# A change to a kernel

A Trainium2 kernel in raw Bass. Each change is traced through the code before it is run; then its result is given, and at the end why.

## The inputs

From the reference program:

~~~python
kernel_name = 'mk_flamingo_gated_d1_seqx_r8_9073a9'
~~~

The reference program's inputs, by name, type and shape:

~~~text
x: float32 [32, 64, 512]
ctx_4096: float32 [32, 64, 512]
g_xattn: float32 [1]
g_ffn: float32 [1]
L0_xattn_Wq: float32 [4096, 512]
L0_xattn_Wk: float32 [1024, 512]
L0_xattn_Wv: float32 [1024, 512]
L0_xattn_Wd: float32 [512, 4096]
L0_ffn_gate_w: float32 [1792, 512]
L0_ffn_gate_su: float32 [1792, 4]
L0_ffn_gate_sv: float32 [4, 512]
L0_ffn_up_w: float32 [1792, 512]
L0_ffn_up_su: float32 [1792, 4]
L0_ffn_up_sv: float32 [4, 512]
L0_ffn_down_w: float32 [512, 1792]
L0_ffn_down_su: float32 [512, 4]
L0_ffn_down_sv: float32 [4, 1792]
~~~

## The kernel

This version passes the check below. Parts that the changes do not touch are left out, as marked.

~~~python
from contextlib import ExitStack
import concourse.bass as bass
from concourse import mybir
F32 = mybir.dt.float32
F32R = mybir.dt.float32r
ALU = mybir.AluOpType
ACT = mybir.ActivationFunctionType
AX = mybir.AxisListType
P = 128
B, S, D = 32, 64, 512
T = B * S
TT = T // P
KC = D // P
HKV, G, DK = 8, 4, 128
C = 256
NCH = T // C
CB = C // S
CT = C // P
NU = HKV * NCH
I = 1792
NJ = I // P
NP = 3 * NJ
R = 4
SCALE = float(DK) ** -0.5
MASKED = -3.0e38
EPS = 1e-5
NB = 2
BT = T // (2 * NB)
NHP = HKV * G // 2
NQ = NB * NHP
NF = NB * NJ
def bass_flamingo_gated_block(nc, x, ctx_t, g_xattn, g_ffn, w1, wq, wd, wf, sf_l, sf_r, out):
    with ExitStack() as es:
        flamingo(nc, es, x, ctx_t, g_xattn, g_ffn, w1, wq, wd, wf, sf_l, sf_r, out)
def flamingo(nc, es, x, ctx_t, g_xattn, g_ffn, w1, wq, wd, wf, sf_l, sf_r, out):
    base = 16512
    def at(kib, name, shape, dt=F32):
        return nc.alloc_sbuf_tensor_at(name, shape, dt, offset=base + int(kib * 1024))
    def sem(name):
        return es.enter_context(nc.semaphore(name))
    def f32(ap):
        return ap.bitcast(F32)
    kd = nc.dram_tensor("k_scratch", [HKV, NCH, P, C], F32).ap()
    vd = nc.dram_tensor("v_scratch", [HKV, NCH, P, CT, DK], F32).ap()
    qd = nc.dram_tensor("q_scratch", [HKV, NCH, P, 2, CB, 2, S], F32).ap()
    ed = nc.dram_tensor("ffn_eff_scratch", [NP, P, D], F32).ap()
# ... lines 47 to 64 left out
    w1_raw = at(23, "w1_raw", [P, 2 * KC * 2, 512])
    wk_hi = at(79, "wk_hi", [P, HKV, KC, DK], F32R)
    wk_lo = at(95, "wk_lo", [P, HKV, KC, DK], F32R)
    c_hi = [at(111, "c_hi0", [P, KC, C], F32R), at(115, "c_hi1", [P, KC, C], F32R)]
    c_lo = [at(119, "c_lo0", [P, KC, C], F32R), at(123, "c_lo1", [P, KC, C], F32R)]
    k_st = at(127, "k_st", [P, HKV, C])
    wv_hi = at(163, "wv_hi", [P, 2, KC, 512], F32R)
    wv_lo = at(179, "wv_lo", [P, 2, KC, 512], F32R)
    v_st = at(195, "v_st", [P, 2, 4, CT, DK])
    c_raw = at(203, "c_raw", [P, KC, C])
    wq_raw = [at(135, "wq_raw0", [P, 2, D]), at(139, "wq_raw1", [P, 2, D])]
    ws = [at(143, "ws0", [P, 4, 2, DK]), at(201, "ws1", [P, 4, 2, DK])]
    wa_hi = [at(147, "wa_hi0", [P, 7, 2, DK], F32R), at(163, "wa_hi1", [P, 7, 2, DK], F32R)]
    wa_lo = [at(154, "wa_lo0", [P, 7, 2, DK], F32R), at(170, "wa_lo1", [P, 7, 2, DK], F32R)]
    q_st = [at(177, "q_st0", [P, 4, CB, 2, S]), at(185, "q_st1", [P, 4, CB, 2, S])]
    s1 = at(193, "s1", [P, BT])
    s5 = at(195, "s5", [P, BT])
    t1 = at(197, "t1", [P, BT])
    t2 = at(199, "t2", [P, BT])
    er_raw = [at(7, "er_raw0", [P, D]), at(205, "er_raw1", [P, D])]
    el_raw = [at(9, "el_raw0", [P, P]), at(207, "el_raw1", [P, P])]
# ... lines 86 to 90 left out
    X = at(23, "X", [P, TT, D])
# ... lines 92 to 118 left out
    bank = [es.enter_context(nc.psum_tensor(f"bank{i}", [P, 512], F32)) for i in range(8)]
# ... lines 120 to 122 left out
    d_ko = [sem(f"d_ko{n}") for n in range(4)]
# ... lines 124 to 141 left out
    a_xt, a_xhi, a_wa, a_s1, a_s5, a_c11 = (sem("a_xt"), sem("a_xhi"), sem("a_wa"), sem("a_s1"), sem("a_s5"),
                                            sem("a_c11"))
    a_lr, a_wd, a_exp, a_pt, a_o, a_xt2 = (sem("a_lr"), sem("a_wd"), sem("a_exp"), sem("a_pt"), sem("a_o"),
                                           sem("a_xt2"))
# ... lines 146 to 150 left out
    v_lr, v_e = sem("v_lr"), sem("v_e")
# ... lines 152 to 156 left out
    E_KV = NP - NQ
    E_FROM = NCH - E_KV // 2
    STATS = {3 * n: 4 + n for n in range(4)}
    APPLY = {3 * n + 1: 4 + n for n in range(4)}
    COLUMNS = {3 * n + 2: 4 + n for n in range(4)}
    X_HI = {3 * n + 3: 4 + n for n in range(4)}
    X_LO = {3 * n + 4: 4 + n for n in range(4)}
    WD_FIRST = range(24, 28)
    def wq_pair(q):
        n = q % NHP
        return n // 2, n % 2
    NWD = NU // 4
    def second(u):
        return u % (NU // 2) // 4, 4 * (u // (NU // 2)) + u % 4
    def last_unit(m):
        return NU // 2 * (m // 4) + NU // 2 - 4 + m % 4
    WD_STEP = {4 * k + 2 + n: (k + 1, (2 * n, 2 * n + 1)) for k in range(NWD - 1) for n in range(2)}
    ROWS1 = {36 + 6 * m: m for m in range(4)}
    COLUMNS1, SUMS1, HI1, LO1 = ({i + n: m for i, m in ROWS1.items()} for n in range(2, 6))
    ROWS2 = {0: 4, 2: 5, 4: 6, 7: 7}
    COLUMNS2 = {i + 2: m for i, m in ROWS2.items()}
    F_FIRST = NU - 3
    def d_buffer(n):
        return 0 if n % 2 == 0 else 1 if n < 9 else 2
    def ffn_tile(n, k):
        return 2 * (4 * (n // NJ) + k % 4) + k // 4
    block = es.enter_context(nc.Block())
    @block.sync
    def _(sp):
        def load_c(c):
            sp.wait_ge(a_chi, c)
            sp.wait_ge(c_split, c)
            sp.dma_start(c_raw[:, :, :], ctx_t[c]).then_inc(d_c, 16)
        def store_k(c):
            for n in range(4):
                sp.wait_ge(a_k, 4 * c + n + 1)
                sp.dma_start(kd[:, c].rearrange("h p t -> p h t")[:, 2 * n:2 * n + 2, :],
                             k_st[:, 2 * n:2 * n + 2, :]).then_inc(d_ko[n], 16)
        def store_v(c):
            for n in range(2):
                if n and c >= E_FROM:
                    load_lr(2 * (c - E_FROM) + 2)
                sp.wait_ge(v_v, 4 * c + 2 * n + 2)
                sp.dma_start(vd[:, c].rearrange("h p t d -> p h (t d)")[:, 4 * n:4 * n + 4, :],
                             v_st[:, n, :, :, :].rearrange("p h t d -> p h (t d)")).then_inc(d_vo[n], 16)
        def load_w1(part):
            i, j = W1_PARTS[part]
            sp.dma_start(w1_raw[:, i:j, :], w1[i:j].rearrange("n p d -> p n d")).then_inc(d_w1[part], 16)
        def load_x(m):
            if m:
                sp.wait_ge(p_xt, 2 * m)
            sp.dma_start(x_st[:, :, :], x[2 * m:2 * m + 2].rearrange("n p d -> p n d")).then_inc(d_x, 16)
        def load_wq(q):
            g, ep = wq_pair(q)
            if q >= 2:
                sp.wait_ge(g_wa, 3 * (q - 1))
            sp.dma_start(wq_raw[q % 2][:, :, :],
                         wq[g][:, ep * 2 * D:(ep + 1) * 2 * D].rearrange("p (e d) -> p e d", e=2)
                         ).then_inc(d_wq[q % 2], 16)
        def load_lr(m):
            if m:
                sp.wait_ge(v_lr, 3 * m)
            if m == E_KV:
                sp.wait_ge(a_chi, NCH)
                sp.wait_ge(c_split, NCH)
            sp.dma_start(el_raw[m >= E_KV][:, :], sf_l[m]).then_inc(d_lr, 16)
            sp.dma_start(er_raw[m >= E_KV][:, :], sf_r[m]).then_inc(d_lr, 16)
        def load_e(m):
            if m:
                sp.wait_ge(v_e, m)
            sp.dma_start(e_raw[:, :], wf[m]).then_inc(d_e, 16)
        def store_e(m):
            sp.wait_ge(v_e, m + 1)
            sp.dma_start(ed[m], e_eff[:, :]).then_inc(d_eo, 16)
        def store_q(q):
# ... lines 232 to 238 left out
        def load_wd(k):
            if k:
                sp.wait_ge(g_wd, 4 * k)
            sp.dma_start(wd_raw[:, :, :], wd[k % HKV].rearrange("p (e d) -> p e d", e=G)).then_inc(d_wd, 16)
# ... lines 243 to 252 left out
        def load_v(u):
            g, c = second(u)
            if u >= 2:
                sp.wait_ge(p_o, u - 1)
            sp.dma_start(v_sb[u % 2][:, :, :], vd[g, c]).then_inc(d_v[u % 2], 16)
# ... lines 258 to 301 left out
        for q in range(NQ):
# ... lines 303 to 312 left out
            if q == NHP + 5:
                sp.wait_ge(v_xlo, 8)
                for n in range(4):
                    sp.wait_ge(d_ko[n], 16 * NCH)
                for n in range(2):
                    sp.wait_ge(d_vo[n], 16 * NCH)
                for u in range(2):
                    load_q_k(u)
                    load_v(u)
        def load_f(n):
            j = n % NJ
            if n:
                sp.wait_ge(g_fw, 3 * n)
            sp.dma_start(f_raw[:, :, :], ed[3 * j:3 * j + 2].rearrange("n p d -> p n d")).then_inc(d_f, 16)
        def load_down(n):
            if n:
                sp.wait_ge(g_dn, n)
            sp.dma_start(dn_raw[:, :], ed[3 * (n % NJ) + 2]).then_inc(d_dn, 16)
        for i in range(NU):
# ... lines 332 to 337 left out
            if i == NU - 8:
                sp.wait_ge(d_eo, 16 * NP)
                for n in range(2):
                    sp.wait_ge(d_qo[n], 16 * NQ // 2)
                load_f(0)
                load_down(0)
# ... lines 344 to 357 left out
    def _(pe):
        def three_pass(to, pairs, start=True, stop=True, onto=False):
            n = 0
            for (ah, al), (bh, bl) in pairs:
                for a, b in ((ah, bh), (ah, bl), (al, bh)):
                    last = pe.matmul(to, a, b, start=(start and n == 0), stop=(stop and n == 3 * len(pairs) - 1),
                                     skip_group_check=onto)
                    n += 1
            return last
        def keys(c):
            p = c % 2
            if c:
                pe.wait_ge(a_chi, c + 1)
                pe.wait_ge(c_split, c + 1)
            for h in range(HKV):
                to = bank[(h // 2) % 2][:, (h % 2) * C:(h % 2 + 1) * C]
                if c == 0:
                    pe.wait_ge(v_wk, h + 1)
                if h % 2 == 0 and not (c == 0 and h < 4):
                    pe.wait_ge(a_k, 4 * c + h // 2 - 1)
                pairs = [((wk_hi[:, h, k, :], wk_lo[:, h, k, :]), (c_hi[p][:, k, :], c_lo[p][:, k, :]))
                         for k in range(KC)]
                if c == 0 and h == 0:
                    pe.wait_ge(v_c0, 1)
                    three_pass(to, pairs[:2], stop=False)
                    pe.wait_ge(c_split, 1)
                    last = three_pass(to, pairs[2:], start=False)
                else:
                    last = three_pass(to, pairs)
                if h % 2:
                    last.then_inc(p_k, 1)
        def values(c):
            p = c % 2
            for n in range(4):
# ... lines 392 to 396 left out
                three_pass(bank[2 + t][:, :],
                           [((c_hi[p][:, k, t * P:(t + 1) * P], c_lo[p][:, k, t * P:(t + 1) * P]),
                             (wv_hi[:, half, k, :], wv_lo[:, half, k, :])) for k in range(KC)]).then_inc(p_v, 1)
                if n == 2 and c >= E_FROM:
                    effective(2 * (c - E_FROM) + 1)
        def columns(m):
            for p in range(2):
                pe.wait_ge(v_xn, 2 * m + p + 1)
                if m:
                    pe.wait_ge(a_xt, 2 * m + p - 1)
                for k in range(KC):
                    last = pe.transpose(bank[4 + p][:, k * P:(k + 1) * P], x_st[:, p, k * P:(k + 1) * P], ident[:, :])
                last.then_inc(p_xt, 1)
        def effective(m):
            pe.wait_ge(v_lr, 3 * (m + 1))
            pe.wait_ge(a_lr, 2 * (m + 1))
            if m:
                pe.wait_ge(v_e, m)
            pe.matmul(bank[7][:, :], el[:, :], er[:, :], start=True, stop=True).then_inc(p_e, 1)
        pe.wait_ge(g_const, 6)
        keys(0)
        keys(1)
        values(0)
        values(1)
        for c in range(2, NCH):
            keys(c)
            if c >= E_FROM:
                effective(2 * (c - E_FROM))
            if 3 <= c <= 6:
                columns(c - 3)
            values(c)
        def product(q, n, to, a, b, onto=False):
            blk, p = q // NHP, q % 2
            three_pass(bank[to][:, :],
                       [((wa_hi[p][:, a, k, :], wa_lo[p][:, a, k, :]),
                         (xc_hi[blk][:, b, k, :], xc_lo[blk][:, b, k, :])) for k in range(2)],
                       start=not onto, onto=onto).then_inc(p_p[n], 1)
        def quad(q):
            pe.wait_ge(a_wa, 3 * (q + 1))
            pe.wait_ge(g_wa, 3 * (q + 1))
            pe.wait_ge(a_xhi, 4 * (q // NHP + 1))
            pe.wait_ge(v_xlo, 4 * (q // NHP + 1))
            if q:
                pe.wait_ge(a_c11, q)
            else:
                pe.wait_ge(a_k, 4 * NCH)
                pe.wait_ge(v_v, 4 * NCH)
            product(q, 1, 0, 0, 0)
            if q:
                pe.wait_ge(v_t2, q)
            product(q, 6, 1, 4, 4)
            if q:
                pe.wait_ge(v_c12, q)
            product(q, 5, 2, 3, 3)
            if q:
                pe.wait_ge(v_c21, q)
            product(q, 4, 3, 2, 6)
            pe.wait_ge(a_s1, q + 1)
            product(q, 2, 0, 1, 1, onto=True)
            pe.wait_ge(v_t1, q + 1)
            product(q, 7, 1, 5, 5, onto=True)
            effective(E_KV + q)
            pe.wait_ge(a_s5, q + 1)
            product(q, 3, 2, 6, 2, onto=True)
            if q in APPLY:
                columns(APPLY[q])
        def scores(u):
            pe.wait_ge(d_q[u % 2], 16 * (u // 2 + 1))
            pe.wait_ge(d_k[u % 2], 16 * (u // 2 + 1))
            if u:
                pe.wait_ge(v_add, u)
            for cb in range(CB):
                for ep in range(2):
                    n = 4 * (cb // 2) + 2 * ep + cb % 2
                    last = pe.matmul(bank[6][:, n * S:(n + 1) * S],
                                     q_sb[u % 2][:, ep, cb, :, :].rearrange("p e s -> p (e s)"),
                                     k_sb[u % 2][:, cb * S:(cb + 1) * S], start=True, stop=True)
            last.then_inc(p_s, 1)
        def prob_transposes(u):
            pe.wait_ge(v_p, u + 1)
            if u:
                pe.wait_ge(a_pt, u)
            else:
                pe.wait_ge(v_e, NP)
            for t in range(CT):
                for ep in range(2):
                    last = pe.transpose(bank[7][:, (2 * t + ep) * P:(2 * t + ep + 1) * P],
                                        prob[:, 4 * t + 2 * ep:4 * t + 2 * ep + 2, :].rearrange("p b k -> p (b k)"),
                                        ident[:, :])
            last.then_inc(p_pt, 1)
        def weighted_values(u):
            pe.wait_ge(a_pt, u + 1)
            pe.wait_ge(d_v[u % 2], 16 * (u // 2 + 1))
            if u:
                pe.wait_ge(v_o, 2 * u)
            else:
                pe.wait_ge(a_xt, 16)
            for t in range(CT):
                for b in range(2):
                    rows = slice(b * S, (b + 1) * S)
                    last = pe.matmul(bank[4 + b][:, t * 256:(t + 1) * 256], v_sb[u % 2][rows, t, :],
                                     pt[rows, t, :], start=True, stop=True)
            last.then_inc(p_o, 1)
        def output(u, t):
            par, ob = (u // 4) % 2, u % 2
            if t == 0:
                pe.wait_ge(a_o, 2 * u + 2)
                pe.wait_ge(v_o, 2 * u + 2)
                pe.wait_ge(g_wd, 4 * (u // 4) + 4)
                pe.wait_ge(a_wd, 4 * (u // 4) + 4)
            if u:
                pe.wait_ge(v_y, 2 * u + t - 1)
            else:
                pe.wait_ge(a_c11, NQ)
                pe.wait_ge(v_t2, NQ)
            three_pass(bank[t if u < NU - 1 else 4 + t][:, :],
                       [((o_hi[ob][:, e, t * P:(t + 1) * P], o_lo[ob][:, e, t * P:(t + 1) * P]),
                         (wd_hi[par][:, e, :], wd_lo[par][:, e, :])) for e in range(G)]).then_inc(p_y, 1)
        def columns2(m, banks):
            for p in range(2):
                pe.wait_ge(g_xn, 2 * m + p + 1)
                for k in range(KC):
                    last = pe.transpose(bank[banks[p]][:, k * P:(k + 1) * P], xn2[:, p, k * P:(k + 1) * P], ident[:, :])
                last.then_inc(p_xt2, 1)
        for q in range(NQ - 1):
            quad(q)
        scores(0)
        quad(NQ - 1)
        for i in range(1, NU + 1):
            if i >= 2:
                output(i - 2, 0)
            if i <= NU:
                prob_transposes(i - 1)
            if i < NU:
                scores(i)
            if i in COLUMNS1:
                if COLUMNS1[i] == 0:
                    pe.wait_ge(v_c12, NQ)
                    pe.wait_ge(v_c21, NQ)
                else:
                    pe.wait_ge(a_xt2, 2 * COLUMNS1[i])
                columns2(COLUMNS1[i], (2, 3))
            if i <= NU:
                weighted_values(i - 1)
            if i >= 2:
                output(i - 2, 1)
        def ffn_product(n, number, to, a, b, onto=False):
            blk = n // NJ
            lo = x2_lo_last[:, :, 0] if blk == 1 and b == 6 else x2_lo[blk][:, :, b]
            three_pass(bank[to][:, :].rearrange("p (s t) -> p s t", s=4),
                       [((wf_hi[:, a, k, :], wf_lo[:, a, k, :]), (x2_hi[blk][:, :, b, k, :], lo[:, :, k, :]))
                        for k in range(2)], start=not onto, onto=onto).then_inc(p_f[number], 1)
        def gate_up(n):
            if n % NJ == 0:
                pe.wait_ge(a_x2hi, 4 * (n // NJ + 1))
                pe.wait_ge(v_x2lo, 4 if n == 0 else 12)
            pe.wait_ge(a_fw, 3 * n + 1)
            pe.wait_ge(g_fw, 3 * n + 1)
            if n:
                pe.wait_ge(v_d, 2 * n - 1)
            else:
                pe.wait_ge(v_y, 2 * (NU - 1))
            ffn_product(n, 1, 0, 0, 0)
            pe.wait_ge(a_fw, 3 * n + 3)
# ... lines 561 to 581 left out
        def down(n):
# ... lines 583 to 586 left out
            if n + 1 in COLUMNS2:
                pe.wait_ge(a_xt2, 2 * COLUMNS2[n + 1] + 2)
            for k in range(8):
                half, cols = k // 4, slice(k % 4 * P, (k % 4 + 1) * P)
                if 8 * n + k >= 4:
                    pe.wait_ge(v_yf, 8 * n + k - 3)
                elif k < 2:
                    pe.wait_ge(v_y, 2 * NU)
                else:
                    pe.wait_ge(v_add if k == 2 else a_pt, NU)
                to = bank[4 + k % 4][:, :]
                pe.matmul(to, d_hi[b][:, half, cols], dn_hi[:, :], start=True, stop=False)
# ... lines 599 to 610 left out
    def _(a):
        def chi(c):
            a.wait_ge(d_c, 16 * (c + 1))
            if c >= 2:
                a.wait_ge(p_v, 4 * (c - 1))
            a.activation(c_hi[c % 2][:, :, :], c_raw[:, :, :], ACT.Copy).then_inc(a_chi, 1)
        def keys_out(c):
            for n in range(4):
                a.wait_ge(p_k, 4 * c + n + 1)
                if c:
                    a.wait_ge(d_ko[n], 16 * c)
                if n == 2 and c >= E_FROM:
                    lr_hi(2 * (c - E_FROM))
                a.activation(k_st[:, 2 * n:2 * n + 2, :], bank[n % 2][:, :].rearrange("p (h t) -> p h t", h=2),
                             ACT.Copy).then_inc(a_k, 1)
        def x_columns(m):
            a.wait_ge(p_xt, 2 * m + 1)
            if m:
                a.wait_ge(v_xlo, m)
            a.activation(xb[:, 1:3, :, :], bank[4][:, :].rearrange("p (n k t) -> p n k t", n=2, k=2),
                         ACT.Copy).then_inc(a_xt, 1)
            a.wait_ge(p_xt, 2 * m + 2)
            a.activation(xb[:, 0:4:3, :, :], bank[5][:, :].rearrange("p (n k t) -> p n k t", n=2, k=2),
                         ACT.Copy).then_inc(a_xt, 1)
        def x_hi(m):
            blk, s = m // 4, m % 4
# ... lines 637 to 639 left out
            if m == 4:
                a.wait_ge(p_k, 4 * NCH)
                a.wait_ge(p_v, 4 * NCH)
            a.activation(xc_hi[blk][:, :, :, s * P:(s + 1) * P].rearrange("p n k t -> p (n k) t"),
                         xb[:, 1:8, :, :].rearrange("p n k t -> p (n k) t"), ACT.Copy).then_inc(a_xhi, 1)
        def left_hi(q):
            p = q % 2
            a.wait_ge(d_wq[p], 16 * (q // 2 + 1))
            if q >= 2:
                a.wait_ge(p_p[3], q - 1)
            if q == 1:
                a.wait_ge(p_v, 4 * NCH)
            a.activation(wa_hi[p][:, 0:2, :, :].rearrange("p n k d -> p (n k d)"), wq_raw[p][:, 0, :],
                         ACT.Copy).then_inc(a_wa, 1)
            a.activation(wa_hi[p][:, 2, :, :].rearrange("p k d -> p (k d)"), wq_raw[p][:, 1, D // 2:],
                         ACT.Copy).then_inc(a_wa, 1)
            a.wait_ge(g_s, 4 * (q + 1))
            a.activation(wa_hi[p][:, 3:7, :, :], ws[p][:, :, :, :], ACT.Copy).then_inc(a_wa, 1)
        def lr_hi(m):
            a.wait_ge(d_lr, 32 * (m + 1))
            if m:
                a.wait_ge(p_e, m)
            a.activation(el[:, :], el_raw[m >= E_KV][:, :], ACT.Copy).then_inc(a_lr, 1)
            a.activation(er[:, :], er_raw[m >= E_KV][:, :], ACT.Copy).then_inc(a_lr, 1)
        def quad(q):
            if q + 1 < NQ:
                left_hi(q + 1)
            a.wait_ge(p_p[1], q + 1)
            if q:
                a.wait_ge(v_t2, q)
            a.activation(s1[:, :], bank[0][:, :], ACT.Copy).then_inc(a_s1, 1)
            lr_hi(E_KV + q)
            a.wait_ge(p_p[5], q + 1)
            if q:
                a.wait_ge(v_c22, q)
            else:
                for n in range(2):
                    a.wait_ge(d_vo[n], 16 * NCH)
            a.activation(s5[:, :], bank[2][:, :], ACT.Copy).then_inc(a_s5, 1)
            if q in COLUMNS:
                x_columns(COLUMNS[q])
            a.wait_ge(p_p[2], q + 1)
            if q >= 2:
                a.wait_ge(d_qo[q % 2], 16 * (q // 2))
            a.activation(q_st[q % 2][:, :, 0:2, 0, :], bank[0][:, :].rearrange("p (n c s) -> p n c s", n=4, c=2),
                         ACT.Copy).then_inc(a_c11, 1)
            if q in X_HI:
                x_hi(X_HI[q])
        def output_hi(k, e):
            if e == 0:
                a.wait_ge(d_wd, 16 * (k + 1))
                if k >= 2:
                    a.wait_ge(p_y, 8 * (k - 1))
                if k == 1:
                    a.wait_ge(p_p[3], NQ)
                    a.wait_ge(v_e, NP)
            a.activation(wd_hi[k % 2][:, e, :], wd_raw[:, e, :], ACT.Copy).then_inc(a_wd, 1)
        def exponentials(u):
            a.wait_ge(v_sub, u + 1)
            a.activation(prob[:, :, :], prob[:, :, :], ACT.Exp, scale=SCALE).then_inc(a_exp, 1)
        def probs_out(u):
            a.wait_ge(p_pt, u + 1)
            if u:
                a.wait_ge(p_o, u)
            a.activation(pt[:, :, :].rearrange("p t k -> p (t k)"), bank[7][:, :], ACT.Copy).then_inc(a_pt, 1)
        def out_hi(u):
            a.wait_ge(p_o, u + 1)
            if u >= 2:
                a.wait_ge(p_y, 2 * u - 2)
            for b in range(2):
                a.activation(o_hi[u % 2][:, :, :].rearrange("p e (t b s) -> p b t e s", t=CT, b=2)[:, b],
                             bank[4 + b][:, :].rearrange("p (t e s) -> p t e s", t=CT, e=G),
                             ACT.Copy).then_inc(a_o, 1)
        def x2_columns(m, banks):
            a.wait_ge(p_xt2, 2 * m + 1)
            if m:
                a.wait_ge(v_x2lo, m if m <= 4 else 2 * m - 4)
            a.activation(xb2[:, 1:3, :, :], bank[banks[0]][:, :].rearrange("p (n k t) -> p n k t", n=2, k=2),
                         ACT.Copy).then_inc(a_xt2, 1)
            a.wait_ge(p_xt2, 2 * m + 2)
            a.activation(xb2[:, 0:4:3, :, :], bank[banks[1]][:, :].rearrange("p (n k t) -> p n k t", n=2, k=2),
                         ACT.Copy).then_inc(a_xt2, 1)
        def x2_hi_of(m):
            blk, s = m // 4, m % 4
            if m < 4:
                a.wait_ge(g_t2, 4 * (m + 1))
            else:
                a.wait_ge(v_x2s, 4 * (m - 3))
            if m == 4:
                a.wait_ge(p_y, 2 * NU)
            if m == 7:
                a.wait_ge(p_yf, 8 * 8)
            a.activation(x2_hi[blk][:, s].rearrange("p n k t -> p (n k) t"),
                         xb2[:, 1:8, :, :].rearrange("p n k t -> p (n k) t"), ACT.Copy).then_inc(a_x2hi, 1)
        def gate_up_hi(n, part):
            if part == 0:
                a.wait_ge(d_f, 16 * (n + 1))
                if n:
                    a.wait_ge(p_f[2], n)
                a.activation(wf_hi[:, 0:2, :, :].rearrange("p n k d -> p (n k d)"), f_raw[:, 0, :],
                             ACT.Copy).then_inc(a_fw, 1)
            if part == 1:
                if n:
                    a.wait_ge(p_f[4], n)
                a.activation(wf_hi[:, 2, :, :].rearrange("p k d -> p (k d)"), f_raw[:, 1, D // 2:],
                             ACT.Copy).then_inc(a_fw, 1)
            if part == 2:
                if n:
                    a.wait_ge(p_f[3], n)
                a.wait_ge(g_fs, 4 * (n + 1))
                a.activation(wf_hi[:, 3:7, :, :], fs[:, :, :, :], ACT.Copy).then_inc(a_fw, 1)
        def down_hi(n):
            a.wait_ge(d_dn, 16 * (n + 1))
            if n:
                a.wait_ge(p_yf, 8 * n)
            a.activation(dn_hi[:, :], dn_raw[:, :], ACT.Copy).then_inc(a_dn, 1)
        def d_hi_of(n, half):
            a.wait_ge(v_m, 2 * n + half + 1)
            if n >= 2:
                a.wait_ge(p_yf, 8 * (n - 1))
            if n == 9:
                a.wait_ge(v_x2lo, 12)
            a.activation(d_hi[d_buffer(n)][:, half, :], bank[2 * half][:, :], ACT.Copy).then_inc(a_d, 1)
        def ffn(n):
            a.wait_ge(p_f[1], n + 1)
            if n:
                a.wait_ge(v_m, 2 * n - 1)
            a.activation(f1[:, :], bank[0][:, :], ACT.Copy).then_inc(a_f1, 1)
            if n in COLUMNS2:
                x2_columns(COLUMNS2[n], (4, 5))
            a.wait_ge(p_f[5], n + 1)
            if n:
                a.wait_ge(v_m, 2 * n)
            a.activation(f5[:, :], bank[2][:, :], ACT.Copy).then_inc(a_f5, 1)
            a.wait_ge(p_f[2], n + 1)
            a.activation(bank[0][:, :], bank[0][:, :], ACT.Silu).then_inc(a_silu, 1)
            if n + 1 < NF:
                gate_up_hi(n + 1, 0)
                gate_up_hi(n + 1, 1)
            if n in COLUMNS2:
                x2_hi_of(COLUMNS2[n])
            d_hi_of(n, 0)
            if n + 1 < NF:
                gate_up_hi(n + 1, 2)
            a.wait_ge(v_f12, n + 1)
            a.activation(bank[2][:, :], bank[2][:, :], ACT.Silu).then_inc(a_silu, 1)
            d_hi_of(n, 1)
            down_hi(n)
        a.wait_ge(d_c0, 16)
        a.activation(c_hi[0][:, :2, :], c_raw[:, :2, :], ACT.Copy).then_inc(a_c0, 1)
        for n in range(HKV):
            if n == 1:
                a.wait_ge(d_c, 16)
                a.activation(c_hi[0][:, 2:, :], c_raw[:, 2:, :], ACT.Copy).then_inc(a_chi, 1)
            a.wait_ge(d_w1[n // 2 + 1 if n else 0], 16)
            a.activation(wk_hi[:, n, :, :].rearrange("p k d -> p (k d)"), w1_raw[:, n, :], ACT.Copy).then_inc(a_w1, 1)
        chi(1)
        keys_out(0)
# ... lines 798 to 801 left out
        for c in range(2, NCH):
            if c + 1 < NCH:
                chi(c + 1)
            keys_out(c)
            if c >= E_FROM:
                lr_hi(2 * (c - E_FROM) + 1)
            if 3 <= c <= 6:
                x_columns(c - 3)
                x_hi(c - 3)
        left_hi(0)
        for q in range(NQ):
            quad(q)
            if q in WD_FIRST:
                if q == WD_FIRST[0]:
                    a.wait_ge(p_p[3], NHP)
                output_hi(0, q - WD_FIRST[0])
        exponentials(0)
        for i in range(1, NU + 1):
            if i <= NU:
                probs_out(i - 1)
                out_hi(i - 1)
            if i < NU:
                exponentials(i)
            if i in COLUMNS1:
                x2_columns(COLUMNS1[i], (2, 3))
            if i in HI1:
                x2_hi_of(HI1[i])
            if i in WD_STEP:
                k, heads = WD_STEP[i]
                for e in heads:
# ... lines 832 to 838 left out
    def _(v):
        def c0_lo(half):
            part = slice(2 * half, 2 * half + 2)
            v.wait_ge(a_chi if half else a_c0, 1)
            v.tensor_tensor(c_lo[0][:, part, :], c_raw[:, part, :], f32(c_hi[0][:, part, :]),
                            ALU.subtract).then_inc(c_split if half else v_c0, 1)
        def values_out(c):
            for n in range(4):
# ... lines 847 to 868 left out
        def stats1(m):
            v.wait_ge(d_x, 16 * (m + 1))
            if m:
                v.wait_ge(v_xn, 2 * m)
            ln_stats(m, lambda p: x_st[:, p, :])
        def apply1(m):
            v.wait_ge(g_pow, m + 1)
            for p in range(2):
                v.tensor_scalar(x_st[:, p, :], x_st[:, p, :], mean[:, p:p + 1], rstd[:, p:p + 1], ALU.subtract,
                                ALU.mult).then_inc(v_xn, 1)
        def x_lo(m):
            blk, s = m // 4, m % 4
            v.wait_ge(a_xhi, m + 1)
            if m == 4:
                v.wait_ge(p_v, 4 * NCH)
                for n in range(4):
                    v.wait_ge(d_ko[n], 16 * NCH)
            cols = slice(s * P, (s + 1) * P)
            v.tensor_tensor(xc_lo[blk][:, :, :, cols].rearrange("p n k t -> p (n k) t"),
                            xb[:, 1:8, :, :].rearrange("p n k t -> p (n k) t"),
                            f32(xc_hi[blk][:, :, :, cols]).rearrange("p n k t -> p (n k) t"),
                            ALU.subtract).then_inc(v_xlo, 1)
        def lr_lo(m):
            v.wait_ge(a_lr, 2 * (m + 1))
            n = m >= E_KV
            for to, raw, part in ((el, el_raw[n], slice(32, 64)), (el, el_raw[n], slice(96, 128)),
                                  (er, er_raw[n], slice(64, 128))):
                v.tensor_tensor(to[part, :], raw[part, :], f32(to[part, :]), ALU.subtract).then_inc(v_lr, 1)
        def effective(m):
            v.wait_ge(p_e, m + 1)
            v.wait_ge(d_e, 16 * (m + 1))
            if m:
                v.wait_ge(d_eo, 16 * m)
            v.tensor_tensor(e_eff[:, :], bank[7][:, :], e_raw[:, :], ALU.mult).then_inc(v_e, 1)
        def quad(q):
            def split(ap):
                return ap.rearrange("p (n c s) -> p n c s", n=4, c=2)
            if q == 0:
                for n in range(2):
                    v.wait_ge(d_vo[n], 16 * NCH)
            else:
                v.wait_ge(v_c12, q)
            v.wait_ge(p_p[6], q + 1)
            v.wait_ge(a_s1, q + 1)
            v.tensor_tensor(t1[:, :], bank[1][:, :], s1[:, :], ALU.add).then_inc(v_t1, 1)
            lr_lo(E_KV + q)
            if q in STATS:
                stats1(STATS[q])
            if q in APPLY:
                apply1(APPLY[q])
            if q in X_LO:
                x_lo(X_LO[q])
            v.wait_ge(p_p[7], q + 1)
            if q:
                v.wait_ge(v_c21, q)
            v.tensor_tensor(t2[:, :], bank[1][:, :], s1[:, :], ALU.add).then_inc(v_t2, 1)
            v.wait_ge(v_t2, q + 1)
            v.wait_ge(a_s5, q + 1)
            if q >= 2:
                v.wait_ge(d_qo[q % 2], 16 * (q // 2))
            to = q_st[q % 2]
            v.tensor_tensor(to[:, :, 2:4, 1, :], split(t2[:, :]), split(s5[:, :]), ALU.add).then_inc(v_c22, 1)
            v.wait_ge(p_p[4], q + 1)
            v.tensor_tensor(to[:, :, 0:2, 1, :], split(t2[:, :]), split(bank[3][:, :]),
                            ALU.subtract).then_inc(v_c21, 1)
            v.wait_ge(p_p[3], q + 1)
            v.tensor_tensor(to[:, :, 2:4, 0, :], split(bank[2][:, :]), split(t1[:, :]), ALU.add).then_inc(v_c12, 1)
            effective(E_KV + q)
        rows = [P, CB * G // 2, S]
        def masked_minus_max(u):
            v.wait_ge(p_s, u + 1)
            if u:
                v.wait_ge(p_pt, u)
            v.tensor_tensor(prob[:, :, :], bank[6][:, :].rearrange("p (n k) -> p n k", k=S),
                            mask[:, :].rearrange("p (o k) -> p o k", o=1).broadcast_to(rows), ALU.add
                            ).then_inc(v_add, 1)
            v.wait_ge(v_add, u + 1)
            v.tensor_reduce(row_max[:, :], prob[:, :, :], AX.X, ALU.max).then_inc(v_max, 1)
            v.wait_ge(v_max, u + 1)
            v.tensor_tensor(prob[:, :, :], prob[:, :, :],
                            row_max[:, :].rearrange("p (n o) -> p n o", o=1).broadcast_to(rows),
                            ALU.subtract).then_inc(v_sub, 1)
        def normalised(u):
            v.wait_ge(a_exp, u + 1)
            v.tensor_reduce(row_sum[:, :], prob[:, :, :], AX.X, ALU.add).then_inc(v_sum, 1)
            v.wait_ge(v_sum, u + 1)
            v.reciprocal(row_inv[:, :], row_sum[:, :]).then_inc(v_inv, 1)
            v.wait_ge(v_inv, u + 1)
            v.tensor_tensor(prob[:, :, :], prob[:, :, :],
                            row_inv[:, :].rearrange("p (n o) -> p n o", o=1).broadcast_to(rows),
                            ALU.mult).then_inc(v_p, 1)
        def out_lo(u):
            if u >= 2:
                v.wait_ge(p_y, 2 * u - 2)
            if u == 1:
                v.wait_ge(d_eo, 16 * NP)
            for b in range(2):
                v.wait_ge(a_o, 2 * u + b + 1)
                lo, hi = (o[:, :, :].rearrange("p e (t b s) -> p b t e s", t=CT, b=2)[:, b]
                          for o in (o_lo[u % 2], o_hi[u % 2]))
                v.tensor_tensor(lo, bank[4 + b][:, :].rearrange("p (t e s) -> p t e s", t=CT, e=G), f32(hi),
                                ALU.subtract).then_inc(v_o, 1)
        def add_to_x(u, t):
            v.wait_ge(p_y, 2 * u + t + 1)
            if u == 0 and t == 0:
                v.wait_ge(d_X, 64)
            to = X[:, CT * second(u)[1] + t, :]
            v.scalar_tensor_tensor(to, bank[t if u < NU - 1 else 4 + t][:, :], tg[:, 0:1], to, ALU.mult, ALU.add).then_inc(v_y, 1)
        def stats2(m):
            v.wait_ge(v_y, 2 * last_unit(m) + 2)
            if m:
                v.wait_ge(g_xn, 2 * m)
            ln_stats(8 + m, lambda p: X[:, 2 * m + p, :])
        def x2_sums(m):
# ... lines 983 to 989 left out
            v.tensor_tensor(xb2[:, 7], xb2[:, 5], xb2[:, 2], ALU.subtract).then_inc(v_x2s, 1)
        def x2_lo_of(m):
            blk, s = m // 4, m % 4
            v.wait_ge(a_x2hi, m + 1)
            for to, part in [(x2_lo[0], slice(0, 7))] if blk == 0 else [(x2_lo[1], slice(0, 6)),
                                                                        (x2_lo_last, slice(6, 7))]:
                v.tensor_tensor(to[:, s].rearrange("p n k t -> p (n k) t"),
                                xb2[:, 1 + part.start:1 + part.stop, :, :].rearrange("p n k t -> p (n k) t"),
                                f32(x2_hi[blk][:, s, part]).rearrange("p n k t -> p (n k) t"),
                                ALU.subtract).then_inc(v_x2lo, 1)
        def ffn_sums(n):
            v.wait_ge(p_f[6], n + 1)
            v.wait_ge(a_f1, n + 1)
            if n:
                v.wait_ge(v_f12, n)
            v.tensor_tensor(ft1[:, :], bank[1][:, :], f1[:, :], ALU.add).then_inc(v_f1, 1)
        def gated(n):
# ... lines 1007 to 1016 left out
            v.tensor_tensor(bank[2][:, :], bank[2][:, :], ft1[:, :], ALU.add).then_inc(v_f12, 1)
        def d_lo_of(n, half):
            v.wait_ge(a_d, 2 * n + half + 1)
            if n >= 2:
                v.wait_ge(p_yf, 8 * (n - 1))
            v.tensor_tensor(d_lo[d_buffer(n)][:, half, :], bank[2 * half][:, :], f32(d_hi[d_buffer(n)][:, half, :]),
                            ALU.subtract).then_inc(v_d, 1)
        def gated_second(n):
            v.wait_ge(a_silu, 2 * n + 2)
            v.wait_ge(g_c22, n + 1)
            v.tensor_tensor(bank[2][:, :], bank[2][:, :], f5[:, :], ALU.mult).then_inc(v_m, 1)
        def add_ffn(n, tiles):
            for k in tiles:
                v.wait_ge(p_yf, 8 * n + k + 1)
                to = X[:, ffn_tile(n, k), :]
                v.scalar_tensor_tensor(to, bank[4 + k % 4][:, :], tg[:, 1:2], to, ALU.mult, ALU.add).then_inc(v_yf, 1)
# ... lines 1033 to 1042 left out
        for n in range(2 * KC):
# ... lines 1044 to 1047 left out
            v.tensor_tensor(wv_lo[:, half, k, :], w1_raw[:, HKV + n, :], f32(wv_hi[:, half, k, :]),
                            ALU.subtract).then_inc(v_wv, 1)
        for c in range(NCH):
            if c >= E_FROM:
                lr_lo(2 * (c - E_FROM))
                effective(2 * (c - E_FROM))
            values_out(c)
            if c >= E_FROM:
                effective(2 * (c - E_FROM) + 1)
            if 3 <= c <= 6:
                x_lo(c - 3)
            if 2 <= c <= 5:
                stats1(c - 2)
                apply1(c - 2)
        for q in range(NQ):
            quad(q)
            if q == NQ - 2:
                masked_minus_max(0)
        v.wait_ge(a_tanh, 1)
        normalised(0)
        for i in range(1, NU + 1):
            if i in ROWS1:
                stats2(ROWS1[i])
            if i >= 2:
                add_to_x(i - 2, 0)
            if i < NU:
                masked_minus_max(i)
            if i <= NU:
                out_lo(i - 1)
            if i < NU:
                normalised(i)
            if i in LO1:
                x2_lo_of(LO1[i])
            if i >= 2:
                add_to_x(i - 2, 1)
        for n in range(NF):
            ffn_sums(n)
            if n in COLUMNS2:
                x2_sums(COLUMNS2[n])
            gated(n)
            if n == 0:
                for t in range(2):
                    add_to_x(NU - 1, t)
            if n >= 2:
                add_ffn(n - 1, range(4))
            if n in COLUMNS2:
                x2_lo_of(COLUMNS2[n])
            d_lo_of(n, 0)
            gated_second(n)
            if n >= 2:
                add_ffn(n - 1, (4, 5))
            d_lo_of(n, 1)
            if n >= 1:
                add_ffn(n - 1, (6, 7) if n >= 2 else range(8))
            if n in ROWS2:
                stats2(ROWS2[n])
        add_ffn(NF - 1, range(8))
    @block.gpsimd
    def _(g):
        g.memset(ident[:, :], 0.0).then_inc(g_const, 1)
        g.memset(mask2[:, :, :], 0.0).then_inc(g_const, 1)
        g.memset(neg_half[:, :], -0.5).then_inc(g_const, 1)
        g.wait_ge(g_const, 3)
# ... lines 1111 to 1114 left out
        def c_lo_of(c):
            g.wait_ge(a_chi, c + 1)
            if c >= 2:
                g.wait_ge(p_v, 4 * (c - 1))
            g.tensor_tensor(c_lo[c % 2][:, :, :], c_raw[:, :, :], f32(c_hi[c % 2][:, :, :]),
                            ALU.subtract).then_inc(c_split, 1)
        def ln_pow(n):
            g.wait_ge(v_eps, n + 1)
            g.tensor_tensor(rstd[:, :], veps[:, :], neg_half[:, :], ALU.pow).then_inc(g_pow, 1)
# ... lines 1124 to 1128 left out
            g.tensor_tensor(xb[:, 5], xb[:, 3], xb[:, 4], ALU.subtract).then_inc(g_t, 1)
            g.wait_ge(g_t, 4 * m + 3)
            g.tensor_tensor(xb[:, 7], xb[:, 5], xb[:, 2], ALU.subtract).then_inc(g_t, 1)
        def left_sums(q):
            p = q % 2
            g.wait_ge(d_wq[p], 16 * (q // 2 + 1))
            if q >= 2:
                g.wait_ge(a_wa, 3 * (q - 1))
            if q == 1:
                g.wait_ge(a_chi, NCH)
                for n in range(2):
                    g.wait_ge(d_vo[n], 16 * NCH)
            a11, a12 = wq_raw[p][:, 0, :D // 2], wq_raw[p][:, 0, D // 2:]
            a21, a22 = wq_raw[p][:, 1, :D // 2], wq_raw[p][:, 1, D // 2:]
            to = [ws[p][:, n, :, :].rearrange("p k d -> p (k d)") for n in range(4)]
            g.tensor_tensor(to[0], a21, a22, ALU.add).then_inc(g_s, 1)
            g.tensor_tensor(to[2], a11, a21, ALU.subtract).then_inc(g_s, 1)
            g.wait_ge(g_s, 4 * q + 1)
            g.tensor_tensor(to[1], to[0], a11, ALU.subtract).then_inc(g_s, 1)
            g.wait_ge(g_s, 4 * q + 3)
            g.tensor_tensor(to[3], a12, to[1], ALU.subtract).then_inc(g_s, 1)
        def left_lo(q):
            p = q % 2
            raws = (wq_raw[p][:, 0, :], wq_raw[p][:, 1, D // 2:], ws[p][:, :, :, :].rearrange("p n k d -> p (n k d)"))
            for n, (part, raw) in enumerate(zip((slice(0, 2), slice(2, 3), slice(3, 7)), raws)):
                g.wait_ge(a_wa, 3 * q + n + 1)
                g.tensor_tensor(wa_lo[p][:, part, :, :].rearrange("p n k d -> p (n k d)"), raw,
                                f32(wa_hi[p][:, part, :, :]).rearrange("p n k d -> p (n k d)"),
                                ALU.subtract).then_inc(g_wa, 1)
        def output_lo(h, e):
            g.wait_ge(a_wd, 4 * h + e + 1)
            g.tensor_tensor(wd_lo[h % 2][:, e, :], wd_raw[:, e, :], f32(wd_hi[h % 2][:, e, :]),
                            ALU.subtract).then_inc(g_wd, 1)
        def apply2(m):
            g.wait_ge(g_pow, 8 + m + 1)
            if m:
                g.wait_ge(p_xt2, 2 * m)
            for p in range(2):
                g.tensor_scalar(xn2[:, p, :], X[:, 2 * m + p, :], mean[:, p:p + 1], rstd[:, p:p + 1], ALU.subtract,
                                ALU.mult).then_inc(g_xn, 1)
# ... lines 1169 to 1197 left out
        def down_lo(n):
            g.wait_ge(a_dn, n + 1)
            g.tensor_tensor(dn_lo[:, :], dn_raw[:, :], f32(dn_hi[:, :]), ALU.subtract).then_inc(g_dn, 1)
        def second_up(n):
            g.wait_ge(v_f2, n + 1)
            g.wait_ge(a_f5, n + 1)
            g.tensor_tensor(f5[:, :], ft2[:, :], f5[:, :], ALU.add).then_inc(g_c22, 1)
# ... lines 1205 to 1258 left out
def kernel(**inputs):
# ... lines 1260 to 1289 left out
    args = [nc.dram_tensor(f"in_{k}", v.shape, F32, kind="ExternalInput").ap() for k, v in arrays.items()]
    out = nc.dram_tensor("out", [TT, P, D], F32, kind="ExternalOutput").ap()
# ... lines 1292 to 1295 left out
~~~

## The check

Each version is built for the chip and then run in the instruction-level simulator with its race detector on. The run must end, and the outputs must be finite and agree with the reference within bounds. A version can fail by a data race, a semaphore race, a deadlock, NaN or inf, wrong values, a read of memory that it has not written, or a refusal by the build. The simulator fills memory that was never written with NaN and refuses most reads of bytes that still belong to an earlier tile. The race detector takes semaphore waits and drains, with what follows from them, as order. Queue order serves between TensorE's matmuls and transposes, except in the row-tile case below; on another engine it does not order a compute instruction's write after an earlier compute instruction's read, whatever the distance. It also counts as data races, when nothing orders them, two engines on one PSUM bank and 32-partition quadrant, reads included; two matmuls from different row tiles of one tiling mode into one bank and quadrant; and two Pool instructions in which different Q7 cores both read or both write the same 16 partitions, the cores being counted from each operand's start partition. A wait on an engine's compute instruction covers its earlier compute instructions. Most reads of SBUF or PSUM bytes last written under another tensor's name are refused, padding included.

## Change 1, to the kernel above

~~~diff
--- before.py
+++ after.py
@@ -73,7 +73,7 @@
     v_st = at(195, "v_st", [P, 2, 4, CT, DK])
     c_raw = at(203, "c_raw", [P, KC, C])
     wq_raw = [at(135, "wq_raw0", [P, 2, D]), at(139, "wq_raw1", [P, 2, D])]
-    ws = [at(143, "ws0", [P, 4, 2, DK]), at(201, "ws1", [P, 4, 2, DK])]
+    ws = [at(143, "ws0", [P, 4, 2, DK]), at(201, "ws1", [P, 4, 2, DK]), at(127, "ws2", [P, 4, 2, DK])]
     wa_hi = [at(147, "wa_hi0", [P, 7, 2, DK], F32R), at(163, "wa_hi1", [P, 7, 2, DK], F32R)]
     wa_lo = [at(154, "wa_lo0", [P, 7, 2, DK], F32R), at(170, "wa_lo1", [P, 7, 2, DK], F32R)]
     q_st = [at(177, "q_st0", [P, 4, CB, 2, S]), at(185, "q_st1", [P, 4, CB, 2, S])]
@@ -412,6 +412,8 @@
             pe.wait_ge(a_lr, 2 * (m + 1))
             if m:
                 pe.wait_ge(v_e, m)
+            if m == NP - 1:
+                pe.wait_ge(a_pt, 1)
             pe.matmul(bank[7][:, :], el[:, :], er[:, :], start=True, stop=True).then_inc(p_e, 1)
         pe.wait_ge(g_const, 6)
         keys(0)
@@ -474,10 +476,12 @@
             last.then_inc(p_s, 1)
         def prob_transposes(u):
             pe.wait_ge(v_p, u + 1)
+            if u == 1:
+                pe.wait_ge(v_e, NP)
             if u:
                 pe.wait_ge(a_pt, u)
             else:
-                pe.wait_ge(v_e, NP)
+                pe.wait_ge(v_e, NP - 1)
             for t in range(CT):
                 for ep in range(2):
                     last = pe.transpose(bank[7][:, (2 * t + ep) * P:(2 * t + ep + 1) * P],
@@ -518,15 +522,17 @@
                 for k in range(KC):
                     last = pe.transpose(bank[banks[p]][:, k * P:(k + 1) * P], xn2[:, p, k * P:(k + 1) * P], ident[:, :])
                 last.then_inc(p_xt2, 1)
-        for q in range(NQ - 1):
+        for q in range(NQ):
+            if q == NQ - 2:
+                scores(0)
+            if q == NQ - 1:
+                prob_transposes(0)
+                scores(1)
+                weighted_values(0)
             quad(q)
-        scores(0)
-        quad(NQ - 1)
-        for i in range(1, NU + 1):
-            if i >= 2:
-                output(i - 2, 0)
-            if i <= NU:
-                prob_transposes(i - 1)
+        for i in range(2, NU + 1):
+            output(i - 2, 0)
+            prob_transposes(i - 1)
             if i < NU:
                 scores(i)
             if i in COLUMNS1:
@@ -536,10 +542,10 @@
                 else:
                     pe.wait_ge(a_xt2, 2 * COLUMNS1[i])
                 columns2(COLUMNS1[i], (2, 3))
-            if i <= NU:
+            if i < NU:
                 weighted_values(i - 1)
-            if i >= 2:
-                output(i - 2, 1)
+            output(i - 2, 1)
+        weighted_values(NU - 1)
         def ffn_product(n, number, to, a, b, onto=False):
             blk = n // NJ
             lo = x2_lo_last[:, :, 0] if blk == 1 and b == 6 else x2_lo[blk][:, :, b]
@@ -619,7 +625,7 @@
                 a.wait_ge(p_k, 4 * c + n + 1)
                 if c:
                     a.wait_ge(d_ko[n], 16 * c)
-                if n == 2 and c >= E_FROM:
+                if n == 1 and c >= E_FROM:
                     lr_hi(2 * (c - E_FROM))
                 a.activation(k_st[:, 2 * n:2 * n + 2, :], bank[n % 2][:, :].rearrange("p (h t) -> p h t", h=2),
                              ACT.Copy).then_inc(a_k, 1)
@@ -654,7 +660,7 @@
             a.activation(wa_hi[p][:, 2, :, :].rearrange("p k d -> p (k d)"), wq_raw[p][:, 1, D // 2:],
                          ACT.Copy).then_inc(a_wa, 1)
             a.wait_ge(g_s, 4 * (q + 1))
-            a.activation(wa_hi[p][:, 3:7, :, :], ws[p][:, :, :, :], ACT.Copy).then_inc(a_wa, 1)
+            a.activation(wa_hi[p][:, 3:7, :, :], ws[2 if q == 1 else p][:, :, :, :], ACT.Copy).then_inc(a_wa, 1)
         def lr_hi(m):
             a.wait_ge(d_lr, 32 * (m + 1))
             if m:
@@ -662,7 +668,10 @@
             a.activation(el[:, :], el_raw[m >= E_KV][:, :], ACT.Copy).then_inc(a_lr, 1)
             a.activation(er[:, :], er_raw[m >= E_KV][:, :], ACT.Copy).then_inc(a_lr, 1)
         def quad(q):
-            if q + 1 < NQ:
+            if q == NQ - 1:
+                probs_out(0)
+                out_hi(0)
+            elif q:
                 left_hi(q + 1)
             a.wait_ge(p_p[1], q + 1)
             if q:
@@ -676,6 +685,10 @@
                 for n in range(2):
                     a.wait_ge(d_vo[n], 16 * NCH)
             a.activation(s5[:, :], bank[2][:, :], ACT.Copy).then_inc(a_s5, 1)
+            if q == 0:
+                left_hi(1)
+            if q >= NQ - 2:
+                exponentials(q - NQ + 2)
             if q in COLUMNS:
                 x_columns(COLUMNS[q])
             a.wait_ge(p_p[2], q + 1)
@@ -776,14 +789,14 @@
             if n + 1 < NF:
                 gate_up_hi(n + 1, 0)
                 gate_up_hi(n + 1, 1)
-            if n in COLUMNS2:
-                x2_hi_of(COLUMNS2[n])
             d_hi_of(n, 0)
             if n + 1 < NF:
                 gate_up_hi(n + 1, 2)
             a.wait_ge(v_f12, n + 1)
             a.activation(bank[2][:, :], bank[2][:, :], ACT.Silu).then_inc(a_silu, 1)
             d_hi_of(n, 1)
+            if n in COLUMNS2:
+                x2_hi_of(COLUMNS2[n])
             down_hi(n)
         a.wait_ge(d_c0, 16)
         a.activation(c_hi[0][:, :2, :], c_raw[:, :2, :], ACT.Copy).then_inc(a_c0, 1)
@@ -815,11 +828,9 @@
                 if q == WD_FIRST[0]:
                     a.wait_ge(p_p[3], NHP)
                 output_hi(0, q - WD_FIRST[0])
-        exponentials(0)
-        for i in range(1, NU + 1):
-            if i <= NU:
-                probs_out(i - 1)
-                out_hi(i - 1)
+        for i in range(2, NU + 1):
+            probs_out(i - 1)
+            out_hi(i - 1)
             if i < NU:
                 exponentials(i)
             if i in COLUMNS1:
@@ -916,12 +927,14 @@
                 stats1(STATS[q])
             if q in APPLY:
                 apply1(APPLY[q])
-            if q in X_LO:
-                x_lo(X_LO[q])
+            if q >= NQ - 2:
+                normalised(q - NQ + 2)
             v.wait_ge(p_p[7], q + 1)
             if q:
                 v.wait_ge(v_c21, q)
             v.tensor_tensor(t2[:, :], bank[1][:, :], s1[:, :], ALU.add).then_inc(v_t2, 1)
+            if q >= NQ - 2:
+                effective(E_KV + q)
             v.wait_ge(v_t2, q + 1)
             v.wait_ge(a_s5, q + 1)
             if q >= 2:
@@ -933,7 +946,10 @@
                             ALU.subtract).then_inc(v_c21, 1)
             v.wait_ge(p_p[3], q + 1)
             v.tensor_tensor(to[:, :, 2:4, 0, :], split(bank[2][:, :]), split(t1[:, :]), ALU.add).then_inc(v_c12, 1)
-            effective(E_KV + q)
+            if q < NQ - 2:
+                effective(E_KV + q)
+            if q in X_LO:
+                x_lo(X_LO[q])
         rows = [P, CB * G // 2, S]
         def masked_minus_max(u):
             v.wait_ge(p_s, u + 1)
@@ -1060,26 +1076,25 @@
                 stats1(c - 2)
                 apply1(c - 2)
         for q in range(NQ):
-            quad(q)
             if q == NQ - 2:
                 masked_minus_max(0)
+            if q == NQ - 1:
+                masked_minus_max(1)
+                out_lo(0)
+            quad(q)
         v.wait_ge(a_tanh, 1)
-        normalised(0)
-        for i in range(1, NU + 1):
+        for i in range(2, NU + 1):
+            add_to_x(i - 2, 0)
+            if i < NU:
+                masked_minus_max(i)
+            out_lo(i - 1)
+            if i < NU:
+                normalised(i)
+            add_to_x(i - 2, 1)
+            if i in LO1:
+                x2_lo_of(LO1[i])
             if i in ROWS1:
                 stats2(ROWS1[i])
-            if i >= 2:
-                add_to_x(i - 2, 0)
-            if i < NU:
-                masked_minus_max(i)
-            if i <= NU:
-                out_lo(i - 1)
-            if i < NU:
-                normalised(i)
-            if i in LO1:
-                x2_lo_of(LO1[i])
-            if i >= 2:
-                add_to_x(i - 2, 1)
         for n in range(NF):
             ffn_sums(n)
             if n in COLUMNS2:
@@ -1088,17 +1103,19 @@
             if n == 0:
                 for t in range(2):
                     add_to_x(NU - 1, t)
-            if n >= 2:
-                add_ffn(n - 1, range(4))
+            if n:
+                add_ffn(n - 1, (0, 1))
+            d_lo_of(n, 0)
+            if n:
+                add_ffn(n - 1, (2, 3))
+            gated_second(n)
+            if n:
+                add_ffn(n - 1, (4,))
+            d_lo_of(n, 1)
+            if n:
+                add_ffn(n - 1, (5, 6, 7))
             if n in COLUMNS2:
                 x2_lo_of(COLUMNS2[n])
-            d_lo_of(n, 0)
-            gated_second(n)
-            if n >= 2:
-                add_ffn(n - 1, (4, 5))
-            d_lo_of(n, 1)
-            if n >= 1:
-                add_ffn(n - 1, (6, 7) if n >= 2 else range(8))
             if n in ROWS2:
                 stats2(ROWS2[n])
         add_ffn(NF - 1, range(8))
@@ -1135,12 +1152,15 @@
             if q >= 2:
                 g.wait_ge(a_wa, 3 * (q - 1))
             if q == 1:
+                for n in range(4):
+                    g.wait_ge(d_ko[n], 16 * NCH)
+            if q == 3:
                 g.wait_ge(a_chi, NCH)
                 for n in range(2):
                     g.wait_ge(d_vo[n], 16 * NCH)
             a11, a12 = wq_raw[p][:, 0, :D // 2], wq_raw[p][:, 0, D // 2:]
             a21, a22 = wq_raw[p][:, 1, :D // 2], wq_raw[p][:, 1, D // 2:]
-            to = [ws[p][:, n, :, :].rearrange("p k d -> p (k d)") for n in range(4)]
+            to = [ws[2 if q == 1 else p][:, n, :, :].rearrange("p k d -> p (k d)") for n in range(4)]
             g.tensor_tensor(to[0], a21, a22, ALU.add).then_inc(g_s, 1)
             g.tensor_tensor(to[2], a11, a21, ALU.subtract).then_inc(g_s, 1)
             g.wait_ge(g_s, 4 * q + 1)
@@ -1149,7 +1169,7 @@
             g.tensor_tensor(to[3], a12, to[1], ALU.subtract).then_inc(g_s, 1)
         def left_lo(q):
             p = q % 2
-            raws = (wq_raw[p][:, 0, :], wq_raw[p][:, 1, D // 2:], ws[p][:, :, :, :].rearrange("p n k d -> p (n k d)"))
+            raws = (wq_raw[p][:, 0, :], wq_raw[p][:, 1, D // 2:], ws[2 if q == 1 else p][:, :, :, :].rearrange("p n k d -> p (n k d)"))
             for n, (part, raw) in enumerate(zip((slice(0, 2), slice(2, 3), slice(3, 7)), raws)):
                 g.wait_ge(a_wa, 3 * q + n + 1)
                 g.tensor_tensor(wa_lo[p][:, part, :, :].rearrange("p n k d -> p (n k d)"), raw,
~~~

### Trace

1. Hunks in order.
- H1: new tensor `ws2` at KiB 127, shape [P,4,2,DK], 4 KiB, over `k_st` (127 to 135).
- H2: PE `effective(NP-1)` waits `a_pt>=1`; bank 7.
- H3: `prob_transposes`: u=1 waits `v_e>=NP`, u=0 waits `v_e>=NP-1`.
- H4: PE `scores(0)` before quad NQ-2; `prob_transposes(0)`, `scores(1)`, `weighted_values(0)` before quad NQ-1; loop from i=2.
- H5: `weighted_values(i-1)` only for i<NU; `weighted_values(NU-1)` moves after `output(NU-2,1)`. Banks 1, 4, 5; `p_o`, `p_y`, `v_y`, `v_o`.
- H6: ACT `lr_hi` in `keys_out` at n=1 instead of 2.
- H7: ACT `left_hi(1)` reads `ws2`.
- H8, H9: ACT quad: `probs_out(0)`, `out_hi(0)` in the last quad, `left_hi(1)` after `s5`, `exponentials(0/1)` in the last two quads.
- H10: `x2_hi_of` after `d_hi_of(n,1)`.
- H11: ACT loop from i=2.
- H12, H13: DVE quad: `normalised`, `effective`, `x_lo` moved.
- H14: DVE `masked_minus_max(0/1)`, `out_lo(0)` before the last quads; loop reordered.
- H15: DVE FFN loop: `add_ffn` split, `x2_lo_of` later.
- H16, H17: Pool `left_sums(1)` waits `d_ko`, writes `ws2`; old waits go to q=3; `left_lo(1)` reads `ws2`.

2. Constants. T=2048, NCH=8, NU=64, NJ=14, NP=42, NHP=16, NQ=32, NF=28, E_KV=10, E_FROM=3. The effective index in quad q is 10+q: quad 30 gives 40, quad 31 gives 41=NP-1.

3. `ws2` (H1, H7, H16, H17). Is `k_st` finished before Pool overwrites it? `left_sums(1)` waits `d_ko[n]>=128` for all four n, the last stores of `k_st`, and each store waited on `a_k`. All four parts `to[0..3]` are written under the name `ws2` before `left_hi(1)` reads after `g_s>=8`; `left_lo(1)` follows `a_wa`. Another tenant of KiB 127 is suggested by `x_lo(4)` waiting `d_ko`: `xc_lo[1]` is declared in lines left out. `x_lo(4)` runs at q=4 after `p_p[3]>=5`, which follows PE quad 1 waiting `a_wa>=6` and `g_wa>=6`, so the readers of `ws2` are done. `ws1` (201 to 205, over `v_st` and `c_raw`) is first written at q=3, which carries `a_chi>=8` and `d_vo>=128`. The removed `d_vo` wait at q=1 guarded only `ws1`.

4. `wa_lo[1]` and `wa_hi[1]` overlay `wv_hi` (163 to 179). `left_hi(1)` keeps `p_v>=32`, and `left_lo(1)` waits `a_wa`, which inherits it. `a_wa` counts keep the order 0, 1, 2.

5. H6. `lr_hi(2(c-3))` waits `p_e>=m`, that is PE `effective(m-1)`, issued in `values(c-1)`, before `keys(c)`. `d_lr` needs `v_lr>=3m`, from chunk c-1. PE `keys(c)` h=4 waits `a_k>=4c+1`, issued at n=0; h=6 waits `a_k>=4c+2`, now behind `lr_hi`. For even m≥2, `load_lr(m)` is in `store_v(c-1)` n=1, which needs `v_v` of chunk c-1 only. The SP main order and the place of `load_lr(0)` are left out; nothing printed forms a cycle.

6. Last two quads, bank 7 (H2, H3, H8, H12).
- PE quad 30 writes `effective(40)`; DVE `effective(40)` after t2 raises `v_e` to 41.
- PE `prob_transposes(0)` waits `v_p>=1` and `v_e>=41`. `v_p` comes from `normalised(0)` in DVE quad 30, which waits `a_exp>=1`; ACT `exponentials(0)` follows `s5` (`p_p[5]>=31`) and `v_sub>=1`. PE product 5 is issued before the wait on `v_t1`, and DVE t1 precedes `normalised`, so this resolves.
- DVE t2 waits `p_p[7]>=31`; PE `effective(40)` follows product 7 and needs `v_lr>=123`, `a_lr>=82`, `v_e>=40`, all earlier. Met.
- ACT `probs_out(0)` reads bank 7 and gives `a_pt=1`; PE `effective(41)` waits on it. `prob_transposes(1)` waits `v_e>=42`. Every reuse of bank 7 has its wait.
- `scores(1)` waits `v_add>=1`; `masked_minus_max(1)` waits `p_s>=2`, `p_pt>=1`. `weighted_values(0)` waits `a_pt>=1`, `a_xt>=16` (last `x_columns` at q=11). `out_hi(0)`, `out_lo(0)` follow `p_o>=1`, `a_o`. PE quad 31 then starts with `a_c11>=31`, done in ACT quad 30.
- The addresses of `o_hi`, `o_lo`, `pt`, `prob` are left out, so their earlier first writes cannot be cleared against other tenants. The SP position of `load_q_k(2)` and `load_v(2)` is also left out.

7. Middle of the attention loop, i=10. PE: `output(8,0)` needs `a_o>=18`, `v_o>=18`, `v_y>=15`; `prob_transposes(9)` needs `v_p>=10`; `weighted_values(9)` needs `v_o>=18`; `output(8,1)` needs `v_y>=16`. DVE: `add_to_x(8,0)` needs `p_y>=17`; `out_lo(9)` needs `a_o` 19, 20, from `out_hi(9)` after `p_o>=10`; then `add_to_x(8,1)` needs `p_y>=18`. `weighted_values(9)` precedes `output(8,1)` on PE, so no circle. `stats2(0)` at i=36 waits `v_y>=2*28+2=58`, long passed. `x2_lo_of` at i=41 waits `a_x2hi>=1`, from ACT at i=40.

8. Last trip, i=64 (H5 against H14).
- PE: `output(62,0)` (`p_y`=125), `prob_transposes(63)` (`p_pt`=64), no scores, no weighted values, `output(62,1)` waits `v_y>=124`, gives `p_y`=126; then `weighted_values(63)` waits `a_pt>=64`, `d_v[1]>=512`, `v_o>=126`.
- DVE: `add_to_x(62,0)` gives `v_y`=125; `out_lo(63)` waits `p_y>=124`, `a_o>=127`; then `add_to_x(62,1)`.
- Does `output(62,1)` need anything behind `out_lo(63)`? It needs `v_y>=2*62+1-1=124`, from `add_to_x(61,1)` at i=63. Met.
- `v_o>=126` comes from `out_lo(62)` at i=63; `a_pt>=64` from `probs_out(63)`, which waits `p_pt>=64`, `p_o>=63`. `p_o` reaches 64, `out_hi(63)` runs, `out_lo(63)` runs. The swap leaves no cycle. Banks 4/5 are free by `v_o>=126`, which covers ACT's reads through `a_o`.

9. FFN loop (H10, H15). `add_ffn(n-1,(0,1))` waits `p_yf>=8(n-1)+1`, now before `d_lo_of(n,0)`, also for n=1. PE `down(n)` waits `a_xt2>=2*COLUMNS2[n+1]+2` and `v_yf>=8n+k-3`; `gate_up(n)` waits `v_d>=2n-1`, from `d_lo_of(n-1,0)`. COLUMNS2 = {2:4, 4:5, 6:6, 9:7}. The PE order of `gate_up`, `down`, `columns2` is left out, as are the first waits of `down`.
- `x2_hi_of(7)` at n=9 waits `p_yf>=64` (`down(7)`), reached earlier. But `d_hi_of(9, 0)` carries `if n == 9: a.wait_ge(v_x2lo, 12)`.
- `v_x2lo` counts: m=0..3 one each (4), m=4..7 two each, so 12 arrives only with `x2_lo_of(7)`; after m=6 it stands at 10.
- DVE `x2_lo_of(7)` waits `a_x2hi>=8`, the increment of `x2_hi_of(7)`.
- Before the change `x2_hi_of(COLUMNS2[n])` stood above `d_hi_of(n, 0)`. After H10 it stands below `d_hi_of(n, 1)` on the same ACT queue. So ACT at n=9 blocks in `d_hi_of(9,0)` on `v_x2lo>=12`, with `a_x2hi` at 7.
- DVE is stuck earlier too: `d_lo_of(9,0)` waits `a_d>=19`, from `d_hi_of(9,0)`, and H15 put `x2_lo_of(7)` after it. No other instruction increments `v_x2lo` in the printed lines. The cycle is closed on every schedule.
- At n=2, 4, 6 `d_hi_of` has no such wait, and `x2_columns(m)` needs `v_x2lo>=2m-4` from the earlier m, so those trips run.

10. Weighing. The cycle of step 9 is certain: ACT waits for `v_x2lo>=12`, which DVE issues only after `a_d>=19` and `a_x2hi>=8`, both behind that wait. A race from the earlier writes of `o_hi`, `o_lo`, `pt` or `prob` (step 6) would be met sooner, but the deciding addresses are left out and no printed line shows one. The run is expected to stop at FFN trip n=9 with a deadlock.

Verdict before the run: it deadlocks (chance of passing: 2 in 100).

### Result

The version deadlocked.

~~~text
DeadlockException: Deadlock detected!
simulate(): machine quiescent with 20 timeline(s) still parked — deadlock:
  Core 0: DVE waits for ACT, ACT waits for DVE.
  Core 0: DVE is stuck at I-15986 (EventSemaphore, just before kernel.py:1038): a_d (Sem198) is 18 and must be >= 19. ACT I-12462 (Activation, kernel.py:775) would add 1, but ACT is stuck at it; 37 more instructions would add to it.
  Core 0: ACT is stuck at I-12462 (Acti
~~~

## Trying a fix

Step 9 found this cycle: DVE waits for `a_d` 19 with 18 reached, and ACT I-12462 is parked in `d_hi_of(9, 0)`. The message is cut before ACT's wait. At n=9 alone, `x2_hi_of(7)` and `x2_lo_of(7)` must both precede the half-0 splits.

~~~diff
--- before.py
+++ after.py
@@ -790,4 +790,6 @@
                 gate_up_hi(n + 1, 0)
                 gate_up_hi(n + 1, 1)
+            if n == 9:
+                x2_hi_of(COLUMNS2[n])
             d_hi_of(n, 0)
             if n + 1 < NF:
@@ -796,5 +798,5 @@
             a.activation(bank[2][:, :], bank[2][:, :], ACT.Silu).then_inc(a_silu, 1)
             d_hi_of(n, 1)
-            if n in COLUMNS2:
+            if n != 9 and n in COLUMNS2:
                 x2_hi_of(COLUMNS2[n])
             down_hi(n)
@@ -1106,4 +1108,6 @@
             if n:
                 add_ffn(n - 1, (0, 1))
+            if n == 9:
+                x2_lo_of(COLUMNS2[n])
             d_lo_of(n, 0)
             if n:
@@ -1115,5 +1119,5 @@
             if n:
                 add_ffn(n - 1, (5, 6, 7))
-            if n in COLUMNS2:
+            if n != 9 and n in COLUMNS2:
                 x2_lo_of(COLUMNS2[n])
             if n in ROWS2:
~~~

At n=9 ACT raises `a_x2hi` to 8, DVE raises `v_x2lo` to 12, and only then do the half-0 splits run. Trips 2, 4 and 6 keep the new order. `x2_lo_of(7)` now follows `add_ffn(8, (0, 1))` instead of four tiles, so an overlay in left-out lines could lose cover; its wait on `a_x2hi` still carries `p_yf>=64`. Later trips or a final race report could show a second fault, but the loop's pattern already ran for eight trips. Chance of passing: 85 in 100.

The patched version passed the check.

The run confirms that the order works within the check, though it was not run on a chip. The patch cures the fault: the wait for 12 stays and both splits of m=7 come ahead of it. It gives up the later placement in trip 9. The forecast's "already ran for eight trips" is false: trips 0 to 8 are nine. The other hunks were not tested alone, so none is proven separately.

## Why change 1 failed

The rule comes from the code: a wait can be met only by increments that do not stand behind it, and the Trainium skill's "PSUM — Partial Sum Buffer" page gives ScalarE and VectorE strict FIFO queues. Before the change `x2_hi_of` stood above `d_hi_of(n, 0)` and `x2_lo_of` above `d_lo_of(n, 0)`. A chip would hang too (not run); the skill's "Debugging Trainium Hangs" names unsatisfiable semaphore waits as a cause.

The trace in hindsight. Step 9 decided it, by the right cause.

Steps 3, 5 and 6 rested partly on left-out lines (the address of `xc_lo[1]`, the SP order, the addresses of `o_hi`, `o_lo`, `pt`, `prob`), as did step 9's "reached earlier" for `p_yf>=64`. The first run got to trip 9, so no earlier cycle stopped it. The patched version keeps the earlier first writes doubted in step 6, and the detector reported no race there; that settles the check, not the chip.

To carry over. When a call is moved later inside a loop trip of a raw Bass engine queue, list every wait on the semaphores it feeds, including waits for one trip only such as `if n == 9`. Check that none now stands ahead of the increment it needs, on the same queue or through the other engine.
